# A change to a kernel

A Trainium2 kernel in raw Bass. Each change is traced through the code before it is run; then its result is given, and at the end why.

## The inputs

From the reference program:

~~~python
kernel_name = 'mk_decoder_preln_d4_seqx_r4_55d34e'
~~~

The reference program's inputs, by name, type and shape:

~~~text
x: float32 [8, 100, 256]
ctx_1024: float32 [8, 361, 256]
ctxb_2048x8: float32 [8, 361, 8]
mask_Bx1x1xS2_if1: int32 [8, 1, 1, 361]
mask_BxSxS2_bk0: bool [8, 100, 361]
L0_attn_w_q: float32 [16, 64, 256]
L0_attn_w_k: float32 [16, 64, 256]
L0_attn_w_v: float32 [16, 64, 256]
L0_attn_w_o: float32 [1024, 256]
L0_xattn_Wq: float32 [256, 256]
L0_xattn_bq: float32 [256]
L0_xattn_Wk: float32 [256, 256]
L0_xattn_bk: float32 [256]
L0_xattn_Wv: float32 [256, 256]
L0_xattn_bv: float32 [256]
L0_xattn_Wo: float32 [256, 256]
L0_xattn_bo: float32 [256]
L0_ffn_Ws1: float32 [256, 128]
L0_ffn_Ws2: float32 [128, 256]
L0_ffn_W1: float32 [8, 256, 128]
L0_ffn_W2: float32 [8, 128, 256]
L0_ffn_Wr: float32 [256, 8]
L1_attn_Wq: float32 [256, 256]
L1_attn_bq: float32 [256]
L1_attn_Wk: float32 [256, 256]
L1_attn_bk: float32 [256]
L1_attn_Wv: float32 [256, 256]
L1_attn_bv: float32 [256]
L1_attn_Wo: float32 [256, 256]
L1_attn_bo: float32 [256]
L1_xattn_Wq: float32 [256, 256]
L1_xattn_bq: float32 [256]
L1_xattn_Wk: float32 [256, 256]
L1_xattn_bk: float32 [256]
L1_xattn_Wv: float32 [256, 256]
L1_xattn_bv: float32 [256]
L1_xattn_Wo: float32 [256, 256]
L1_xattn_bo: float32 [256]
L1_ffn_gate_w: float32 [256, 8]
L1_ffn_gate_b: float32 [8]
L1_ffn_w1: float32 [8, 256, 1024]
L1_ffn_b1: float32 [8, 1024]
L1_ffn_w2: float32 [8, 1024, 256]
L1_ffn_b2: float32 [8, 256]
L1_ffn_ws1: float32 [256, 1024]
L1_ffn_bs1: float32 [1024]
L1_ffn_ws2: float32 [1024, 256]
L1_ffn_bs2: float32 [256]
L2_attn_delta: float32 [256, 2, 1]
L2_attn_alpha: float32 [256, 2, 1]
L2_attn_beta: float32 [256, 2, 1]
L2_attn_gamma: float32 [256, 2]
L2_attn_omega: float32 [256]
L2_xattn_Wq: float32 [256, 256]
L2_xattn_Wkv: float32 [512, 256]
L2_xattn_Wout: float32 [256, 256]
L2_ffn_Wr: float32 [8, 256]
L2_ffn_W1: float32 [8, 256, 1024]
L2_ffn_W2: float32 [8, 1024, 256]
L3_attn_q_c: float32 [64, 256]
L3_attn_beta: float32 [16]
L3_attn_Wq: float32 [256, 256]
L3_attn_bq: float32 [256]
L3_attn_Wk: float32 [256, 256]
L3_attn_bk: float32 [256]
L3_attn_Wv: float32 [256, 256]
L3_attn_bv: float32 [256]
L3_attn_Wo: float32 [256, 256]
L3_attn_bo: float32 [256]
L3_xattn_Wq: float32 [256, 256]
L3_xattn_Wk: float32 [256, 256]
L3_xattn_Wv: float32 [256, 256]
L3_xattn_Wo: float32 [256, 256]
L3_xattn_bo: float32 [256]
L3_ffn_Wg: float32 [256, 256]
L3_ffn_bg: float32 [256]
L3_ffn_We: float32 [8, 256, 256]
L3_ffn_be: float32 [8, 256]
~~~

## The kernel

This version passes the check below. Parts that the changes do not touch are left out, as marked.

~~~python
from contextlib import ExitStack
import numpy as np
import concourse.bass as bass
from concourse import mybir
B, S, E = 8, 100, 256
P = 128
KC = E // P
SKV = 361
CH = 121
NCH = 3
PADKV = CH * NCH
LAST = SKV - CH * (NCH - 1)
# ... lines 13 to 22 left out
class Net:
    def __init__(self, nc, ctx, dram):
        self.nc, self.ctx, self.dram = nc, ctx, dram
        self.x = ctx.enter_context(nc.sbuf_tensor("x", [S, B, E], F32))
        self.ident = ctx.enter_context(nc.sbuf_tensor("ident", [P, P], F32))
# ... lines 28 to 31 left out
        self.wide = ctx.enter_context(nc.psum_tensor("wide", [P, 4, 512], F32))
        self.turned = ctx.enter_context(nc.psum_tensor("turned", [P, 2, 512], F32))
        self.summed = ctx.enter_context(nc.psum_tensor("summed", [P, 2, 512], F32))
# ... lines 35 to 106 left out
def l0_attn(net):
    nc, dram = net.nc, net.dram
    H, D, G = 16, 64, 4
    HD = H * D
    MC = HD // P
    PER = MC // 2
    NG = H // G
# ... lines 114 to 131 left out
    with ExitStack() as ctx:
        def sb(name, shape, dt=F32):
            return ctx.enter_context(nc.sbuf_tensor("l0a_" + name, shape, dt))
        wq, wk, wv = (sb(n, [P, KC, HD]) for n in ("wq", "wk", "wv"))
        wo = sb("wo", [P, MC, E])
        causal = sb("causal", [S, S])
        pairs = [(wq[:], dram["l0a_wq"]), (wk[:], dram["l0a_wk"]), (wv[:], dram["l0a_wv"]),
                 (wo[:], dram["l0a_wo"]), (causal[:], dram["causal"])]
# ... lines 140 to 143 left out
        v1 = sb("v1", [S, 2, H, D + 1])
# ... lines 145 to 148 left out
        rs = sb("rs", [S, H])
        y = sb("y", [S, 2, H, D])
        yt = sb("yt", [P, MC, S])
        sem = {n: net.sem("l0a_" + n) for n in (
            "loaded", "var_ready", "std_ready", "xn_ready", "side_psum", "side_done0", "side_done1",
            "s_psum", "s_ready", "p_ready", "pt_psum", "pt_ready", "y_psum", "y_ready")}
        side_done = (sem["side_done0"], sem["side_done1"])
        scored, side, turned, summed = net.wide[:, 0:2, :], net.wide[:, 2:4, :], net.turned, net.summed
# ... lines 157 to 175 left out
        with nc.Block() as block:
# ... lines 177 to 180 left out
            def _(pe):
# ... lines 182 to 205 left out
                            pe.wait_ge(sem["y_ready"], (b + 1) * NG)
# ... lines 207 to 224 left out
                def weigh(b, n, g, slot):
                    if g == 0:
                        wait_read(pe, "v0", b)
                        wait_read(pe, "v1", b)
                    pe.wait_ge(sem["pt_ready"], n + 1)
                    if not isinstance(n, int) or n >= 2:
                        pe.wait_ge(sem["y_ready"], n - 1)
                    for j in range(G):
                        last = pe.matmul(summed[0:S, g % 2, j * (D + 1):(j + 1) * (D + 1)], pt[:, g % 2, j, :],
                                         v1[:, slot, first_head(g) + 2 * j, :], start=True, stop=True)
                    last.then_inc(sem["y_psum"], 1)
                def step(b, slot, g):
# ... lines 237 to 267 left out
            def _(act):
# ... lines 269 to 285 left out
                        act.wait_ge(sem["y_psum"], n - 1)
                    act.activation(pt[:, g % 2], turned[0:S, g % 2, 0:G * S].rearrange("s (j t) -> s j t", j=G), ACT.Copy).then_inc(sem["pt_ready"], 1)
                def step(b, slot, g):
# ... lines 289 to 309 left out
            def _(dve):
# ... lines 311 to 322 left out
                def shift(n, g):
# ... lines 324 to 326 left out
                    one = sc[:, g % 2]
# ... lines 328 to 334 left out
                def divide(n, g, slot):
                    dve.wait_ge(sem["y_psum"], n + 1)
                    got = summed[0:S, g % 2, 0:G * (D + 1)].rearrange("s (j d) -> s j d", j=G)
                    dve.reciprocal(rs[:, g * G:(g + 1) * G].unsqueeze(2), got[:, :, D:D + 1])
                    dve.drain()
                    dve.tensor_tensor(y[:, slot, first_head(g):first_head(g) + 2 * G - 1:2, :], got[:, :, 0:D],
                                      rs[:, g * G:(g + 1) * G].unsqueeze(2).broadcast_to([S, G, D]), ALU.mult).then_inc(sem["y_ready"], 1)
                def step(b, slot, g):
                    n = b * NG + g
                    if has("xt", b) and g == 0:
                        normalise(dve, net, xn[:], b + 1).then_inc(sem["xn_ready"], 1)
                    shift(n, g)
                    for place in range(3):
                        for what in TIMETABLE[g][place]:
                            if has(what, b) and what in BY_VECTOR:
                                piece(what, b + 1 if what in FRONT else b - 1, 1 - slot)
                        if place == 1 and (not isinstance(n, int) or n >= 2):
                            divide(n - 2, (g - 2) % NG, slot if g >= 2 else 1 - slot)
# ... lines 353 to 366 left out
def cross_attn(net, name, H, rope=False, biases=False, mask=None, gate=False):
    nc, dram = net.nc, net.dram
    D = E // H
    HP = P // D
# ... lines 371 to 375 left out
    V = 32 if upright else D + 1
# ... lines 377 to 381 left out
    with ExitStack() as ctx:
        def sb(n, shape, dt=F32):
            return ctx.enter_context(nc.sbuf_tensor(name + "_" + n, shape, dt))
        w = {n: sb(n, [P, KC, E]) for n in ("wq", "wk", "wv", "wo")}
        pairs = [(w[n][:], dram[name + "_" + n]) for n in w]
        headmask = sb("headmask", [P, HP])
        pairs.append((headmask[:], dram[f"headmask{D}"]))
        bo = None
# ... lines 390 to 393 left out
        if name + "_bo" in dram:
            bo = sb("bo", [P, E])
# ... lines 396 to 408 left out
        if mask:
            words = sb("words", [S, 2, dram[mask[0]].shape[-1]], I32)
            bias = sb("bias", [S, 2, SKV])
# ... lines 412 to 416 left out
        qm = sb("qm", [P, 2, KC, HP, S])
        kt = sb("kt", [P, 2, KC, PADKV])
        v1 = sb("v1", [CH, 2, NCH, H, V])
# ... lines 420 to 422 left out
        rs = sb("rs", [S, H])
        y = sb("y", [S, H, D])
        if upright:
            sums = sb("sums", [P, H // 4, S])
        yt = sb("yt", [P, KC, S])
        delta = sb("delta", [S, E])
        mark = sb("mark", [1, 1])
        sem = {n: net.sem(name + "_" + n) for n in (
            "loaded", "ctx0", "ctx1", "mask_used", "var_ready", "std_ready", "cleared", "gate_sum", "gate_ready", "xn_ready",
            "side_psum", "side_done", "front_ready", "s_psum", "m_ready", "p_ready", "pt_psum", "pt_even", "pt_odd",
            "y_psum", "y_ready", "q_ready", "qm_ready")}
        side, summed = net.summed[:, 1, :], net.summed[:, 0, :]
        wide, turned = net.wide, net.turned
# ... lines 436 to 449 left out
                engine.wait_ge(sem["y_psum"], g - 1)
# ... lines 451 to 467 left out
        with nc.Block() as block:
# ... lines 469 to 487 left out
            def _(pe):
# ... lines 489 to 523 left out
                        pe.wait_ge(sem["y_ready"], b + 1)
# ... lines 525 to 528 left out
                            pe.wait_ge(sem["y_ready"], b + 1)
# ... lines 530 to 546 left out
                def weigh(b, g, h, slot):
                    pe.wait_ge(pt_ready[h % 2], b * (H // 2) + h // 2 + 1)
                    if h == 0 and (not isinstance(b, int) or b >= 1):
                        pe.wait_ge(sem["y_ready"], b)
                    for c in range(NCH):
                        if upright:
                            last = pe.matmul(summed[(h % 4) * V:(h % 4 + 1) * V, (h // 4) * S:(h // 4 + 1) * S], v1[:, slot, c, h, :],
                                             pt[:, h % 4, c, :], start=c == 0, stop=c == NCH - 1)
                        else:
                            last = pe.matmul(summed[0:S, h * V:(h + 1) * V], pt[:, h % 4, c, :], v1[:, slot, c, h, :],
                                             start=c == 0, stop=c == NCH - 1)
                    last.then_inc(sem["y_psum"], 1)
                def step(b, slot, i):
# ... lines 560 to 562 left out
                        pe.wait_ge(sem["qm_ready"], b + 1)
# ... lines 564 to 593 left out
            def _(act):
# ... lines 595 to 617 left out
                def take(b):
                    act.wait_ge(sem["y_psum"], (b + 1) * H)
                    act.activation(sums[:], summed[:, 0:H // 4 * S].rearrange("p (a s) -> p a s", s=S), ACT.Copy).then_inc(sem["y_ready"], 1)
                def step(b, slot, i):
# ... lines 622 to 640 left out
            def _(pool):
                def by_head(b, slot, first):
                    pool.wait_ge(sem["q_ready"], b + 1)
                    for m in range(KC):
                        last = pool.tensor_tensor(qm[:, slot, m], qt[:, m, :].unsqueeze(1).broadcast_to([P, HP, S]),
                                                  headmask[:].unsqueeze(2).broadcast_to([P, HP, S]), ALU.mult)
                    last.then_inc(sem["qm_ready"], 1)
# ... lines 648 to 655 left out
            def _(dve):
# ... lines 657 to 670 left out
                def piece(what, n, b, slot):
# ... lines 672 to 703 left out
                    elif what in ("v0", "v1"):
                        dve.wait_ge(sem["side_psum"], n + 1)
                        for c in (0, 1) if what == "v0" else (2,):
                            rows = CH if c < NCH - 1 else LAST
                            got = side[0:rows, (c % 2) * E:(c % 2 + 1) * E].rearrange("s (h d) -> s h d", h=H)
# ... lines 709 to 738 left out
                def divide(bank):
                    got = bank.rearrange("s (h d) -> s h d", h=H)
                    dve.reciprocal(rs[:].unsqueeze(2), got[:, :, D:D + 1])
                    dve.drain()
                    return dve.tensor_tensor(y[:], got[:, :, 0:D], rs[:].unsqueeze(2).broadcast_to([S, H, D]), ALU.mult)
                def divide_batch(b):
                    dve.wait_ge(sem["y_psum"], (b + 1) * H)
                    divide(summed[0:S, 0:H * V]).then_inc(sem["y_ready"], 1)
                def step(b, slot, i):
# ... lines 748 to 778 left out
def cross_attn16(net, name, rope=False, biases=False, key_mask=False, gate=False, load=False):
    nc, dram = net.nc, net.dram
    H, D, V, Q = 16, 16, 32, 4
    NQ = H // Q
    QUADS = B * NQ
    SCALE = D ** -0.5
    R = 32
# ... lines 786 to 791 left out
    with ExitStack() as ctx:
        def sb(n, shape, dt=F32):
            return ctx.enter_context(nc.sbuf_tensor(name + "_" + n, shape, dt))
# ... lines 795 to 797 left out
        keys_pairs, values_pairs, pairs = [(w["wk"][:], dram[name + "_wk"])], [(w["wv"][:], dram[name + "_wv"])], []
# ... lines 799 to 814 left out
        bo = None
        if name + "_bo" in dram:
            bo = sb("bo", [S, E])
# ... lines 818 to 830 left out
        sums = both[:].rearrange("p a k b s -> p (a k b s)").rearrange("p (b g s) -> p b g s", b=B, g=NQ)
# ... lines 832 to 835 left out
        v1 = sb("v1", [CH, B, NCH, H, V])
        mx = sb("mx", [S, 2, P])
        rs = sb("rs", [S, 2, H])
        y = sb("y", [S, 2, H, D])
        yt = sb("yt", [P, 2, KC, S])
        delta = sb("delta", [S, 2, E])
        sem = {n: net.sem(name + "_" + n) for n in (
            "wk_loaded", "wv_loaded", "loaded", "var_ready", "std_ready", "gate_sum", "gate_ready", "ones_ready", "q4_clear", "kt_clear", "mask_ready",
            "unit_psum", "unit0_free", "unit1_free", "unit2_free", "unit3_free", "xn_ready", "xt_ready", "kraw_ready", "qraw_ready",
            "v_psum", "v_ready", "k_ready", "q_ready", "kt0_spread", "kt1_spread", "kt2_spread", "kt3_spread", "q0_spread", "q1_spread", "mask_spread",
            "s_psum", "m_ready", "mt_psum", "q2_ready", "t_even", "t_odd", "p_ready", "w_psum", "sums_ready",
            "back_psum", "y_ready", "yt_psum", "yt_ready", "out_psum", "out_done")}
# ... lines 848 to 851 left out
        wide, weighed = net.wide, net.summed[:, 0, :]
# ... lines 853 to 867 left out
        unit = {what: u for u, what in enumerate(order)}
# ... lines 869 to 873 left out
        with nc.Block() as block:
# ... lines 875 to 907 left out
            def _(pe):
                def project(what):
# ... lines 910 to 968 left out
                def weigh(n):
                    b, g = n // NQ, n % NQ
                    pe.wait_ge(sem["p_ready"], Q * (n + 1))
                    if g == 0 and b >= 1:
                        pe.wait_ge(sem["sums_ready"], b)
                    for c in range(NCH):
                        for j in range(Q):
                            i = TURN[j]
                            last = pe.matmul(weighed[i * V:(i + 1) * V, g * S:(g + 1) * S], v1[0:rows_of(c), b, c, Q * g + i, :],
                                             pt[0:rows_of(c), (Q * n + j) % 8, c, :], start=c == 0, stop=c == NCH - 1)
                    last.then_inc(sem["w_psum"], 1)
                def back(b):
                    pe.wait_ge(sem["sums_ready"], b + 1)
                    if b >= 2:
                        pe.wait_ge(sem["y_ready"], b - 1)
                    for g in range(NQ):
                        last = pe.transpose(wide[0:S, b % 2, g * P:(g + 1) * P], sums[:, b, g, :], net.ident[:])
                    last.then_inc(sem["back_psum"], 1)
                def turn_y(b):
                    pe.wait_ge(sem["y_ready"], b + 1)
                    if b >= 2:
                        pe.wait_ge(sem["yt_ready"], b - 1)
                    for k in range(KC):
                        last = pe.transpose(wide[:, 2 + b % 2, k * S:(k + 1) * S], y[:, b % 2].rearrange("s h d -> s (h d)")[:, k * P:(k + 1) * P], net.ident[0:S, 0:S])
                    last.then_inc(sem["yt_psum"], 1)
                def project_y(b):
                    pe.wait_ge(sem["yt_ready"], b + 1)
                    if b >= 2:
                        pe.wait_ge(sem["out_done"], b - 1)
                    for k in range(KC):
                        last = pe.matmul(net.turned[0:S, b % 2, 0:E], yt[:, b % 2, k, :], w["wo"][:, k, :], start=k == 0, stop=k == KC - 1)
                    last.then_inc(sem["out_psum"], 1)
# ... lines 1001 to 1055 left out
            def _(act):
# ... lines 1057 to 1093 left out
                            act.wait_ge(sem["w_psum"], n - 1)
                        act.activation(pt[:, h % 8], scored[h % 3][0:CH, 0:NCH * S].rearrange("s (c t) -> s c t", c=NCH), ACT.Exp).then_inc(sem["p_ready"], 1)
                def take(b):
                    act.wait_ge(sem["w_psum"], (b + 1) * NQ)
                    act.activation(sums[:, b], weighed[:, 0:NQ * S].rearrange("p (a s) -> p a s", s=S), ACT.Copy).then_inc(sem["sums_ready"], 1)
                def copy_yt(b):
                    act.wait_ge(sem["yt_psum"], b + 1)
                    if b >= 2:
                        act.wait_ge(sem["out_psum"], b - 1)
                    act.activation(yt[:, b % 2], wide[:, 2 + b % 2, 0:KC * S].rearrange("p (k s) -> p k s", k=KC), ACT.Copy).then_inc(sem["yt_ready"], 1)
# ... lines 1104 to 1129 left out
            def _(dve):
# ... lines 1131 to 1146 left out
                def values(b):
                    dve.wait_ge(sem["v_psum"], b + 1)
                    for c0, n in ((0, 2), (2, 1)):
                        rows = rows_of(c0)
                        got = v_bank[c0 // 2][0:rows, b % 2, 0:n * E].rearrange("s (c h d) -> s c h d", c=n, h=H)
# ... lines 1152 to 1231 left out
                def got(b):
                    return wide[0:S, b % 2, 0:H * V].rearrange("s (h d) -> s h d", h=H)
                def invert(b):
                    dve.wait_ge(sem["back_psum"], b + 1)
                    dve.reciprocal(rs[:, b % 2].unsqueeze(2), got(b)[:, :, D:D + 1])
                def divide(b):
                    if b >= 2:
                        dve.wait_ge(sem["yt_psum"], b - 1)
                    dve.tensor_tensor(y[:, b % 2], got(b)[:, :, 0:D], rs[:, b % 2].unsqueeze(2).broadcast_to([S, H, D]), ALU.mult).then_inc(sem["y_ready"], 1)
                def add_bias(b):
                    dve.wait_ge(sem["out_psum"], b + 1)
                    dve.tensor_tensor(delta[:, b % 2], net.turned[0:S, b % 2, 0:E], bo[:], ALU.add).then_inc(sem["out_done"], 1)
                def add(b):
                    if bo is not None:
                        dve.tensor_tensor(net.x[:, b, :], net.x[:, b, :], delta[:, b % 2], ALU.add)
                    else:
                        dve.wait_ge(sem["out_psum"], b + 1)
                        dve.tensor_tensor(net.x[:, b, :], net.x[:, b, :], net.turned[0:S, b % 2, 0:E], ALU.add).then_inc(sem["out_done"], 1)
# ... lines 1250 to 1267 left out
def top_two_vector(dve, net, t, gap_ready, exp_ready, both=None, both_ready=None):
# ... lines 1269 to 1302 left out
def l0_ffn(net):
# ... lines 1304 to 1308 left out
    with ExitStack() as ctx:
        def sb(n, shape, dt=F32):
            return ctx.enter_context(nc.sbuf_tensor("l0f_" + n, shape, dt))
# ... lines 1312 to 1329 left out
        banks = [summed[0:S, 0, 0:E], summed[0:S, 1, 0:E], turned[0:S, 0, 0:E], turned[0:S, 1, 0:E]]
        w_loaded = [sem[f"w{i}"] for i in range(SLOTS)]
        with nc.Block() as block:
            @block.sync
            def _(sp):
# ... lines 1335 to 1340 left out
                with sp.Fori(1, ROUNDS) as r:
                    for slot in range(SLOTS):
                        sp.wait_ge(sem["y_psum"], (SLOTS * (r - 1) + slot + 1) * B)
                        load_expert(SLOTS * r + slot, slot)
            @block.tensor
            def _(pe):
# ... lines 1347 to 1369 left out
                with pe.Fori(0, ROUNDS) as r:
                    first_layer(r, 0)
                    for slot in range(SLOTS):
# ... lines 1373 to 1376 left out
                        for b in range(B):
                            pe.wait_ge(sem["y_added"], e * B + b + 1)
                            pe.matmul(banks[b % 4], hidden[:, slot, b * S:(b + 1) * S], w2[:, slot, :],
                                      start=True, stop=True).then_inc(sem["y_psum"], 1)
            @block.scalar
            def _(act):
                norm_stats_scalar(act, net, sem["var_ready"], sem["std_ready"])
                for b in range(B):
                    act.wait_ge(sem["xt_psum"], b + 1)
                    act.activation(xt[:, :, b * S:(b + 1) * S], turned[:, b % 2, 0:KC * S].rearrange("p (k s) -> p k s", k=KC),
                                   ACT.Copy).then_inc(sem["xt_ready"], 1)
                act.wait_ge(sem["gap_ready"], 1)
                act.activation(t.exp[:], t.gap[:], ACT.Exp).then_inc(sem["exp_ready"], 1)
                act.drain()
                act.activation(relu[0:1, 0, 0:1], t.exp[0:1, 0, :], ACT.Copy).then_inc(sem["h_ready"], 2)
                act.drain()
                with act.Fori(0, ROUNDS) as r:
                    for slot in range(SLOTS):
                        for half in range(2):
# ... lines 1396 to 1398 left out
                            act.activation(hidden[:, slot, half * HALF:(half + 1) * HALF], relu[:, half, :], ACT.Square).then_inc(sem["h_ready"], 1)
            @block.vector
            def _(dve):
# ... lines 1402 to 1414 left out
                dve.tensor_tensor(part[:], t.hot[0][:], t.prob[0][:].broadcast_to([S, B, NE]), ALU.mult)
                dve.tensor_tensor(t.hot[1][:], t.hot[1][:], t.prob[1][:].broadcast_to([S, B, NE]), ALU.mult)
# ... lines 1417 to 1420 left out
                dve.memset(part[0:1, 0, 0:1], 0.0).then_inc(sem["y_added"], len(banks))
                dve.drain()
                with dve.Fori(0, ROUNDS) as r:
                    for slot in range(SLOTS):
                        e = SLOTS * r + slot
                        dve.tensor_copy(weight[:], combine[:, e, :])
                        dve.drain()
                        for b in range(B):
                            dve.wait_ge(sem["y_psum"], e * B + b + 1)
                            dve.scalar_tensor_tensor(out=net.x[:, b, :], in0=banks[b % 4], scalar=weight[:, b:b + 1],
                                                     in1=net.x[:, b, :], op0=ALU.mult, op1=ALU.add).then_inc(sem["y_added"], 1)
                        dve.drain()
# ... lines 1433 to 1447 stand in the diff
        xn = sb("xn", [S, 2, E])
        xt = sb("xt", [P, KC, B, S])
        qk = sb("qk", [S, B, 2 * E])
# ... lines 1451 to 1481 stand in the diff
                load_weights(sp, net, pairs, sem["loaded"])
            @block.tensor
            def _(pe):
                def turn_x(b, slot, first):
                    pe.wait_ge(sem["xn_ready"], b + 1)
                    if not first:
                        pe.wait_ge(sem["xt_ready"], b - 1)
                    for k in range(KC):
                        last = pe.transpose(turned[:, slot, k * S:(k + 1) * S], xn[:, slot, k * P:(k + 1) * P], net.ident[0:S, 0:S])
# ... lines 1491 to 1493 left out
                for b in range(B):
                    pe.wait_ge(sem["xt_ready"], b + 1)
                    if b >= 2:
                        pe.wait_ge(sem["qkv_ready"], b - 1)
                    for w, out in ((wqk, wide[0:S, b % 2, :]), (wv, wide[0:S, 2 + b % 2, 0:E])):
                        for k in range(KC):
                            last = pe.matmul(out, xt[:, k, b, :], w[:, k, :], start=k == 0, stop=k == KC - 1)
# ... lines 1501 to 1556 stand in the diff
                def copy_xt(b, slot, first):
                    act.wait_ge(sem["xt_psum"], b + 1)
                    act.activation(xt[:, :, bass.ds(b, 1), :].rearrange("p k o s -> p k (o s)"),
                                   turned[:, slot, 0:KC * S].rearrange("p (k s) -> p k s", k=KC), ACT.Copy).then_inc(sem["xt_ready"], 1)
                by_pairs(act, B, copy_xt)
                with act.Fori(0, B) as b:
                    act.wait_ge(sem["qkv_ready"], b + 1)
# ... lines 1564 to 1611 stand in the diff
                def normal(b, slot, first):
                    if not first:
                        dve.wait_ge(sem["xt_psum"], b - 1)
                    normalise(dve, net, xn[:, slot, :], b).then_inc(sem["xn_ready"], 1)
                def take(b, slot, first):
                    dve.wait_ge(sem["qkv_psum"], b + 1)
                    dve.tensor_tensor(qk[:, bass.ds(b, 1), :].rearrange("s o n -> s (o n)"), wide[0:S, slot, :], bqk[:], ALU.add)
                    dve.tensor_tensor(v1[:, bass.ds(b, 1), :, 0:D].rearrange("s o h d -> s (o h) d"),
                                      wide[0:S, 2 + slot, 0:E].rearrange("s (h d) -> s h d", h=H),
                                      bv[:].rearrange("s (h d) -> s h d", h=H), ALU.add).then_inc(sem["qkv_ready"], 1)
                by_pairs(dve, B, normal)
                dve.wait_ge(sem["loaded"], n_loaded)
                by_pairs(dve, B, take)
                with dve.Fori(0, B) as b:
                    dve.wait_ge(sem["sq_ready"], b + 1)
                    last = dve.tensor_reduce(norm[:, b, :], sq[:, b, :].rearrange("s (h d) -> s h d", d=D), X_AX, ALU.add)
                dve.drain()
                dve.memset(delta[0:1, 0:1], 0.0).then_inc(sem["sum_ready"], 1)
                dve.wait_ge(sem["root_ready"], 1)
                dve.tensor_scalar(norm[:], norm[:], 1e-8, None, ALU.add)
                dve.drain()
# ... lines 1633 to 1683 stand in the diff
    F = 1024
    FC = F // P
    TOP = 2
    RT = 2
    CR = RT * S
    MOST = B * S // CR
# ... lines 1690 to 1694 left out
    with ExitStack() as ctx:
        def sb(n, shape, dt=F32):
            return ctx.enter_context(nc.sbuf_tensor("l1f_" + n, shape, dt))
# ... lines 1698 to 1723 left out
        place = sb("place", [S, TOP, B])
# ... lines 1725 to 1730 left out
        back = sb("back", [S, TOP * B, E])
# ... lines 1732 to 1751 left out
        with nc.Block() as block:
            @block.sync
            def _(sp):
# ... lines 1755 to 1757 left out
                with sp.Fori(0, NT) as n:
                    sp.dma_start(sorted_x.rearrange("(n r s) d -> n s r d", r=RT, s=S)[n],
                                 zeros[:].unsqueeze(1).broadcast_to([S, RT, E])).then_inc(sem["cleared"], 16)
# ... lines 1761 to 1767 left out
            def _(pool):
                def load_pack(n):
                    pool.indirect_dma_start(out=pack[:, n % 2, :], out_offset=None, in_=dram["l1f_pack"],
                                            in_offset=bass.IndirectOffsetOnAxis(ap=packi[:, n:n + 1], axis=0)).then_inc(w_loaded[n % 2], 16)
                    pool.indirect_dma_start(out=b2[:, n % 2, :], out_offset=None, in_=dram["l1f_b2"],
                                            in_offset=bass.IndirectOffsetOnAxis(ap=experti[:, n:n + 1], axis=0)).then_inc(w_loaded[n % 2], 16)
# ... lines 1774 to 1782 left out
                for n in range(2, NT):
                    pool.wait_ge(sem["y_ready"], n - 1)
# ... lines 1785 to 1947 left out
def l2_attn(net):
    nc, dram = net.nc, net.dram
    N = 2
    with ExitStack() as ctx:
        def sb(n, shape, dt=F32):
            return ctx.enter_context(nc.sbuf_tensor("l2a_" + n, shape, dt))
# ... lines 1954 to 2043 left out
def l2_ffn(net):
# ... lines 2045 to 2047 left out
    TOP = 2
# ... lines 2049 to 2052 left out
    with ExitStack() as ctx:
        def sb(n, shape, dt=F32):
            return ctx.enter_context(nc.sbuf_tensor("l2f_" + n, shape, dt))
# ... lines 2056 to 2070 left out
        place = sb("place", [S, TOP, B])
# ... lines 2072 to 2076 left out
        back = sb("back", [S, TOP * B, E])
# ... lines 2078 to 2231 left out
def l3_attn(net):
    nc, dram = net.nc, net.dram
    H, D, C, T = 16, 16, 64, B
# ... lines 2235 to 2245 left out
    with ExitStack() as ctx:
        def sb(n, shape, dt=F32):
            return ctx.enter_context(nc.sbuf_tensor("l3a_" + n, shape, dt))
        wqk, wv, wo = sb("wqk", [P, KC, 2 * E]), sb("wv", [P, KC, E]), sb("wo", [P, KC, E])
        bqk, bv, bo = sb("bqk", [S, 2 * E]), sb("bv", [S, E]), sb("bo", [S, E])
# ... lines 2251 to 2261 left out
        qk = sb("qk", [S, T, 2 * E])
# ... lines 2263 to 2277 left out
        delta = sb("delta", [S, E])
# ... lines 2279 to 2286 left out
        with nc.Block() as block:
# ... lines 2288 to 2390 left out
            def _(pool):
# ... lines 2392 to 2408 left out
                def weigh(t):
# ... lines 2410 to 2430 left out
            def _(dve):
# ... lines 2432 to 2442 left out
                def take(t):
                    one = qk[:, t, :]
# ... lines 2445 to 2456 left out
                def scores(t):
                    n, at = t + 1, pairs_before(t)
                    dve.tensor_tensor(small[:, 0:n, :], qk[:, 0:n, E:2 * E], qk[:, t, 0:E].unsqueeze(1).broadcast_to([S, n, E]), ALU.mult)
                    dve.drain()
                    last = dve.tensor_reduce(score[:, at:at + n, :], small[:, 0:n, :].rearrange("s t (h d) -> s t h d", h=H), X_AX, ALU.add)
                    if t == T - 1:
                        last.then_inc(sem["scored"], 1)
                    dve.drain()
# ... lines 2465 to 2472 left out
                def shift(t):
                    one = ex[:, t % 2]
# ... lines 2475 to 2503 left out
                def add(t):
                    dve.drain()
                    dve.wait_ge(sem["out_psum"], t + 1)
                    dve.tensor_tensor(delta[:], summed[0:S, t % 2, 0:E], bo[:], ALU.add).then_inc(sem["added"], 1)
                    dve.drain()
                    dve.tensor_tensor(net.x[:, t, :], net.x[:, t, :], delta[:], ALU.add)
# ... lines 2510 to 2520 left out
def l3_ffn(net):
    nc, dram = net.nc, net.dram
    BANKS = NE * E // 512
    with ExitStack() as ctx:
        def sb(n, shape, dt=F32):
            return ctx.enter_context(nc.sbuf_tensor("l3f_" + n, shape, dt))
# ... lines 2527 to 2545 left out
        with nc.Block() as block:
# ... lines 2547 to 2586 left out
            def _(act):
                norm_stats_scalar(act, net, sem["var_ready"], sem["std_ready"])
                def copy_xt(b, slot, first):
                    act.wait_ge(sem["xt_psum"], b + 1)
                    act.activation(xt[:, :, bass.ds(b, 1), :].rearrange("p k o s -> p k (o s)"),
                                   turned[:, slot, 0:KC * S].rearrange("p (k s) -> p k s", k=KC), ACT.Copy).then_inc(sem["xt_ready"], 1)
                by_pairs(act, B, copy_xt)
                for b in range(B):
                    act.wait_ge(sem["top_ready"], b + 1)
                    act.activation(ex[:, b, :], lg[:, b, :], ACT.Exp, bias=ntop[:, b, :], accum_out=sm[:, b, :]).then_inc(sem["ex_ready"], 1)
                act.wait_ge(sem["ht_psum"], 1)
                act.activation(hot_t[:].rearrange("e (a b) s -> e a (b s)", a=2), turned[0:NE, :, 0:4 * S], ACT.Copy).then_inc(sem["ht_ready"], 1)
            @block.vector
            def _(dve):
# ... lines 2601 to 2627 left out
                dve.tensor_tensor(hot[:], expert[:].broadcast_to([S, B, NE]), iota[:], ALU.is_equal).then_inc(sem["hot_ready"], 1)
                dve.drain()
                def choose(b, slot, first):
                    one = acc[:, slot, :]
                    dve.wait_ge(sem["b_psum"], b + 1)
                    dve.tensor_copy(one, summed[0:S, slot, 0:E]).then_inc(sem["b_read"], 1)
# ... lines 2634 to 2648 left out
def more_layouts(a, d, wide, col):
# ... lines 2650 to 2678 left out
    d["l3a_bqk"] = np.concatenate([a["L3_attn_bq"], a["L3_attn_bk"]])
# ... lines 2680 to 2683 left out
    blocks = np.zeros((H, D, H, C), np.float32)
# ... lines 2685 to 2687 left out
    d["l3a_qc"] = np.stack([blocks[m * half:(m + 1) * half, :, m * half:(m + 1) * half].reshape(P, half * C) for m in range(KC)], axis=1)
# ... lines 2689 to 2713 left out
def _layouts(a):
    def wide(w):
        return w.reshape(-1, P, w.shape[-1]).transpose(1, 0, 2)
    def col(b):
        return b.reshape(-1, P).T
    d = {"x": a["x"], "ident": np.eye(P, dtype=np.float32)}
    d["causal"] = np.where(np.arange(S)[:, None] < np.arange(S)[None, :], np.float32(NEG), np.float32(0))
    d["ctxt"] = a["ctx_1024"].transpose(0, 2, 1).reshape(B, KC, P, SKV).transpose(0, 2, 1, 3)
# ... lines 2722 to 2727 stand in the diff
    for k, n in (("l0x", "L0_xattn"), ("l1x", "L1_xattn")):
        for m in "qkvo":
            d[f"{k}_w{m}"] = wide(a[f"{n}_W{m}"])
        for m in "qk":
            d[f"{k}_b{m}"] = col(a[f"{n}_b{m}"])
        for m in "vo":
# ... lines 2734 to 2741 left out
    bits = np.zeros((B, S, -(-SKV // 4) * 4), np.bool_)
    bits[:, :, 0:SKV] = a["mask_BxSxS2_bk0"]
    d["query_mask"] = bits.view(np.int32)
    D = 16
    r = np.arange(P) % D
    inv = (1.0 / np.float32(10000.0) ** (np.arange(0, D, 2, dtype=np.float32) / np.float32(D))).astype(np.float32)
    angle = (np.arange(SKV, dtype=np.float32)[None, :] * inv[r % (D // 2)][:, None]).astype(np.float32)
    d["rope_cos"], d["rope_sin"] = np.cos(angle), np.sin(angle)
    swap = np.zeros((P, P), np.float32)
# ... lines 2751 to 2754 left out
    rows = np.minimum(np.arange(PADKV), SKV - 1)
    d["energy"] = a["ctxb_2048x8"][:, rows].reshape(B * NCH, CH, 8).transpose(1, 0, 2)
    more_layouts(a, d, wide, col)
    return {k: np.ascontiguousarray(v) for k, v in d.items()}
def kernel(**inputs):
# ... lines 2760 to 2762 left out
    arrays = {k + "_dram": v for k, v in _layouts({k: np.asarray(v) for k, v in inputs.items()}).items()}
# ... lines 2764 to 2768 left out
~~~

## The check

Each version is built for the chip and then run in the instruction-level simulator with its race detector on. The run must end, and the outputs must be finite and agree with the reference within bounds. A version can fail by a data race, a semaphore race, a deadlock, NaN or inf, wrong values, a read of memory that it has not written, or a refusal by the build. The simulator fills memory that was never written with NaN and refuses most reads of bytes that still belong to an earlier tile.

## Change 1, to the kernel above

~~~diff
--- before.py
+++ after.py
@@ -1433,15 +1433,15 @@
 @sublayer
 def l1_attn(net):
     nc, dram = net.nc, net.dram
-    H, D, G = 16, 16, 4
-    HP, NG = P // D, H // G
+    H, D, V, Q, R = 16, 16, 32, 4, 32
+    NQ = H // Q
     with ExitStack() as ctx:
         def sb(n, shape, dt=F32):
             return ctx.enter_context(nc.sbuf_tensor("l1a_" + n, shape, dt))
         wqk, wv, wo = sb("wqk", [P, KC, 2 * E]), sb("wv", [P, KC, E]), sb("wo", [P, KC, E])
         bqk, bv, bo = sb("bqk", [S, 2 * E]), sb("bv", [S, E]), sb("bo", [S, E])
-        headmask = sb("headmask", [P, HP])
-        pairs = [(wqk[:], dram["l1a_wqk"]), (wv[:], dram["l1a_wv"]), (wo[:], dram["l1a_wo"]), (headmask[:], dram["headmask16"]),
+        headmask = sb("headmask", [P, 2])
+        pairs = [(wqk[:], dram["l1a_wqk"]), (wv[:], dram["l1a_wv"]), (wo[:], dram["l1a_wo"]), (headmask[:], dram["headmask2"]),
                  (bqk[:], dram["l1a_bqk"].partition_broadcast(S)), (bv[:], dram["l1a_bv"].partition_broadcast(S)),
                  (bo[:], dram["l1a_bo"].partition_broadcast(S))]
         n_loaded = 16 * len(pairs)
@@ -1451,31 +1451,24 @@
         sq = sb("sq", [S, B, 2 * E])
         unit = sb("unit", [S, 2 * E])
         norm = sb("norm", [S, B, 2 * H])
-        qkt = sb("qkt", [P, 2 * KC, S])
-        km = sb("km", [P, KC, HP, S])
-        v1 = sb("v1", [S, B, H, D + 1])
+        qkt = sb("qkt", [P, 2, 2 * KC, S])
+        qm = sb("qm", [P, 2, KC, 2, S])
+        v1 = sb("v1", [S, B, H, V])
         shift = sb("shift", [S, 1])
-        num, den, wt = sb("num", [S, H, S]), sb("den", [S, H, S]), sb("wt", [S, H, S])
+        num, den = sb("num", [S, Q, NQ, S]), sb("den", [S, Q, NQ, S])
+        wt = sb("wt", [S, 2, Q, NQ, S])
+        sums = sb("sums", [P, 2, NQ, S])
         rs = sb("rs", [S, H])
-        y = sb("y", [S, H, D])
-        yt = sb("yt", [P, KC, S])
+        y = sb("y", [S, 2, H, D])
+        yt = sb("yt", [P, 2, KC, S])
         delta = sb("delta", [S, E])
         sem = {n: net.sem("l1a_" + n) for n in (
             "loaded", "var_ready", "std_ready", "xn_ready", "xt_psum", "xt_ready", "qkv_psum", "qkv_ready", "sq_ready", "sum_ready",
-            "root_ready", "qk_ready", "qkt_psum", "qkt_ready", "heads0_ready", "heads1_ready", "cos_psum", "den_ready", "wt_ready", "y_psum", "y_ready",
-            "yt_psum", "yt_ready", "out_psum")}
+            "root_ready", "qk_ready", "qkt_psum", "qkt_ready", "qm_ready", "cos_psum", "den_ready", "wt_ready", "w_psum", "sums_ready",
+            "back_psum", "y_ready", "yt_psum", "yt_ready", "out_psum", "out_done")}
         wide, turned, summed = net.wide, net.turned, net.summed
-        def in_order(engine, step):
-            step(0)
-            with engine.Fori(1, B - 2) as b:
-                step(b)
-            step(B - 2)
-            step(B - 1)
-        def exists(b):
-            return not isinstance(b, int) or 0 <= b < B
-        def by_head(engine, m):
-            return engine.tensor_tensor(km[:, m], qkt[:, KC + m, :].unsqueeze(1).broadcast_to([P, HP, S]),
-                                        headmask[:].unsqueeze(2).broadcast_to([P, HP, S]), ALU.mult)
+        def bank_and_place(h):
+            return (h % 8) // 2, 2 * (h // 8) + h % 2
         with nc.Block() as block:
             @block.sync
             def _(sp):
@@ -1501,56 +1494,70 @@
                     last.then_inc(sem["qkv_psum"], 1)
                 def turn_qk(b):
                     pe.wait_ge(sem["qk_ready"], b + 1)
+                    if b >= 1:
+                        pe.wait_ge(sem["qkt_ready"], b)
                     for c in range(2 * KC):
                         last = pe.transpose(turned[:, 0, c * S:(c + 1) * S],
                                             unit[:, c * P:(c + 1) * P], net.ident[0:S, 0:S])
                     last.then_inc(sem["qkt_psum"], 1)
-                def cosines(b, g):
-                    if g % (NG // KC) == 0:
-                        pe.wait_ge(sem[f"heads{g // (NG // KC)}_ready"], b + 1)
-                    for j in range(G):
-                        h = g * G + j
-                        last = pe.matmul(wide[0:S, g, j * S:(j + 1) * S], km[:, h // HP, h % HP, :], qkt[:, h // HP, :],
-                                         start=True, stop=True)
-                    last.then_inc(sem["cos_psum"], 1)
-                def weigh(b, g):
-                    if g == 0 and exists(b - 1):
+                def cosines(b, pair):
+                    if pair == 0:
+                        pe.wait_ge(sem["qm_ready"], b + 1)
+                    if b >= 1:
+                        pe.wait_ge(sem["wt_ready"], Q * (b - 1) + 2 * pair + 2)
+                    for g in range(NQ):
+                        for i in (2 * pair, 2 * pair + 1):
+                            last = pe.matmul(wide[0:S, i, g * S:(g + 1) * S], qkt[R * i:R * (i + 1), b % 2, KC + g // 2, :],
+                                             qm[R * i:R * (i + 1), b % 2, g // 2, g % 2, :], start=True, stop=True)
+                            if g == NQ - 1:
+                                last.then_inc(sem["cos_psum"], 1)
+                def weigh(b):
+                    pe.wait_ge(sem["wt_ready"], Q * (b + 1))
+                    if b >= 1:
+                        pe.wait_ge(sem["sums_ready"], b)
+                    for g in range(NQ):
+                        for j in range(Q):
+                            i, place = bank_and_place(Q * g + j)
+                            last = pe.matmul(summed[j * V:(j + 1) * V, 0, g * S:(g + 1) * S], v1[:, b, Q * g + j, :], wt[:, b % 2, i, place, :],
+                                             start=True, stop=True)
+                    last.then_inc(sem["w_psum"], 1)
+                def back(b):
+                    pe.wait_ge(sem["sums_ready"], b + 1)
+                    if b >= 1:
                         pe.wait_ge(sem["y_ready"], b)
-                    pe.wait_ge(sem["wt_ready"], b * NG + g + 1)
-                    for h in range(g * G, g * G + G):
-                        last = pe.matmul(summed[0:S, 0, h * (D + 1):(h + 1) * (D + 1)], wt[:, h, :],
-                                         v1[:, bass.ds(b, 1), h, :].rearrange("s o d -> s (o d)"), start=True, stop=True)
-                    if g == NG - 1:
-                        last.then_inc(sem["y_psum"], 1)
+                    for g in range(NQ):
+                        last = pe.transpose(turned[0:S, 1, g * P:(g + 1) * P], sums[:, b % 2, g, :], net.ident[:])
+                    last.then_inc(sem["back_psum"], 1)
                 def turn_y(b):
                     pe.wait_ge(sem["y_ready"], b + 1)
+                    if b >= 1:
+                        pe.wait_ge(sem["out_done"], b)
                     for k in range(KC):
-                        last = pe.transpose(turned[:, 1, k * S:(k + 1) * S],
-                                            y[:].rearrange("s h d -> s (h d)")[:, k * P:(k + 1) * P], net.ident[0:S, 0:S])
+                        last = pe.transpose(summed[:, 1, k * S:(k + 1) * S],
+                                            y[:, b % 2].rearrange("s h d -> s (h d)")[:, k * P:(k + 1) * P], net.ident[0:S, 0:S])
                     last.then_inc(sem["yt_psum"], 1)
                 def project(b):
                     pe.wait_ge(sem["yt_ready"], b + 1)
                     for k in range(KC):
-                        last = pe.matmul(summed[0:S, 1, 0:E], yt[:, k, :], wo[:, k, :], start=k == 0, stop=k == KC - 1)
+                        last = pe.matmul(summed[0:S, 1, E:2 * E], yt[:, b % 2, k, :], wo[:, k, :], start=k == 0, stop=k == KC - 1)
                     last.then_inc(sem["out_psum"], 1)
-                def step(b):
-                    for g in range(NG):
-                        weigh(b, g)
-                        if exists(b + 1):
-                            cosines(b + 1, g)
-                        if exists(b - 1) and g == 0:
-                            turn_y(b - 1)
-                        if exists(b - 1) and g == 2:
-                            project(b - 1)
-                    if exists(b + 2):
+                turn_qk(0)
+                turn_qk(1)
+                for b in range(B + 3):
+                    if b < B:
+                        cosines(b, 0)
+                    if 2 <= b <= B + 1:
+                        back(b - 2)
+                    if b < B:
+                        cosines(b, 1)
+                    if 1 <= b <= B:
+                        weigh(b - 1)
+                    if b >= 3:
+                        project(b - 3)
+                    if 2 <= b <= B + 1:
+                        turn_y(b - 2)
+                    if b + 2 < B:
                         turn_qk(b + 2)
-                turn_qk(0)
-                for g in range(NG):
-                    cosines(0, g)
-                turn_qk(1)
-                in_order(pe, step)
-                turn_y(B - 1)
-                project(B - 1)
             @block.scalar
             def _(act):
                 norm_stats_scalar(act, net, sem["var_ready"], sem["std_ready"])
@@ -1564,48 +1571,54 @@
                     act.activation(sq[:, b, :], qk[:, b, :], ACT.Square).then_inc(sem["sq_ready"], 1)
                 act.wait_ge(sem["sum_ready"], 1)
                 act.activation(norm[:], norm[:], ACT.Sqrt).then_inc(sem["root_ready"], 1)
+                act.preload_act_table_set("natural_log_exp_and_others")
                 def copy_qkt(b):
                     act.wait_ge(sem["qkt_psum"], b + 1)
-                    act.activation(qkt[:], turned[:, 0, 0:2 * KC * S].rearrange("p (k s) -> p k s", k=2 * KC), ACT.Copy).then_inc(sem["qkt_ready"], 1)
-                def logarithm(b, g):
-                    act.wait_ge(sem["cos_psum"], b * NG + g + 1)
-                    act.activation(den[:, g * G:(g + 1) * G, :], wide[0:S, g, 0:G * S].rearrange("s (j t) -> s j t", j=G),
-                                   ACT.Ln, bias=shift[:], scale=-1.0)
-                def scores(groups):
+                    if b >= 2:
+                        act.wait_ge(sem["cos_psum"], Q * (b - 1))
+                    act.activation(qkt[:, b % 2], turned[:, 0, 0:2 * KC * S].rearrange("p (k s) -> p k s", k=2 * KC), ACT.Copy).then_inc(sem["qkt_ready"], 1)
+                def scores(b, pair):
+                    banks = (2 * pair, 2 * pair + 1)
+                    act.wait_ge(sem["cos_psum"], Q * b + 2 * pair + 2)
+                    if b >= 1:
+                        act.wait_ge(sem["wt_ready"], Q * (b - 1) + 2 * pair + 2)
+                    for i in banks:
+                        act.activation(den[:, i], wide[0:S, i, 0:NQ * S].rearrange("s (j t) -> s j t", j=NQ), ACT.Ln, bias=shift[:], scale=-1.0)
+                    for i in banks:
+                        act.activation(num[:, i], wide[0:S, i, 0:NQ * S].rearrange("s (j t) -> s j t", j=NQ), ACT.Square, bias=1.0)
                     act.drain()
-                    for g in groups:
-                        got = wide[0:S, g, 0:G * S].rearrange("s (j t) -> s j t", j=G)
-                        one = den[:, g * G:(g + 1) * G, :]
-                        act.activation(num[:, g * G:(g + 1) * G, :], got, ACT.Square, bias=1.0)
-                        act.activation(one, one, ACT.Exp, scale=-1.0).then_inc(sem["den_ready"], 1)
+                    for i in banks:
+                        act.activation(den[:, i], den[:, i], ACT.Exp, scale=-1.0).then_inc(sem["den_ready"], 1)
                 def copy_yt(b):
                     act.wait_ge(sem["yt_psum"], b + 1)
-                    act.activation(yt[:], turned[:, 1, 0:KC * S].rearrange("p (k s) -> p k s", k=KC), ACT.Copy).then_inc(sem["yt_ready"], 1)
-                def step(b):
-                    for g in range(NG):
-                        if exists(b + 1):
-                            logarithm(b + 1, g)
-                        if exists(b - 1) and g == 0:
-                            copy_yt(b - 1)
-                        if exists(b + 2) and g == NG - 1:
-                            copy_qkt(b + 2)
-                        if exists(b + 1) and g % 2:
-                            scores((g - 1, g))
+                    if b >= 2:
+                        act.wait_ge(sem["out_psum"], b - 1)
+                    act.activation(yt[:, b % 2], summed[:, 1, 0:KC * S].rearrange("p (k s) -> p k s", k=KC), ACT.Copy).then_inc(sem["yt_ready"], 1)
                 copy_qkt(0)
-                for g in range(NG):
-                    logarithm(0, g)
                 copy_qkt(1)
-                scores(range(NG))
-                in_order(act, step)
-                copy_yt(B - 1)
+                for b in range(B + 3):
+                    if b < B:
+                        scores(b, 0)
+                    if b >= 3:
+                        copy_yt(b - 3)
+                    if b < B:
+                        scores(b, 1)
+                    if b + 2 < B:
+                        copy_qkt(b + 2)
             @block.gpsimd
             def _(pool):
                 pool.wait_ge(sem["loaded"], n_loaded)
-                with pool.Fori(0, B) as b:
+                for b in range(B):
                     pool.wait_ge(sem["qkt_ready"], b + 1)
-                    by_head(pool, 1).then_inc(sem["heads1_ready"], 1)
+                    if b >= 2:
+                        pool.wait_ge(sem["cos_psum"], Q * (b - 1))
+                    for m in range(KC):
+                        last = pool.tensor_tensor(qm[:, b % 2, m], qkt[:, b % 2, m, :].unsqueeze(1).broadcast_to([P, 2, S]),
+                                                  headmask[:].unsqueeze(2).broadcast_to([P, 2, S]), ALU.mult)
+                    last.then_inc(sem["qm_ready"], 1)
             @block.vector
             def _(dve):
+                dve.memset(v1[:, :, :, D + 1:V], 0.0)
                 dve.memset(v1[:, :, :, D:D + 1], 1.0)
                 dve.memset(shift[:], 1.1)
                 norm_stats_vector(dve, net, sem["var_ready"], sem["std_ready"])
@@ -1633,51 +1646,52 @@
                 dve.reciprocal(norm[:], norm[:])
                 dve.drain()
                 def shorten(b):
-                    if not (isinstance(b, int) and b == 0):
+                    if b >= 1:
                         dve.wait_ge(sem["qkt_psum"], b)
-                    dve.tensor_tensor(unit[:].rearrange("s (h d) -> s h d", d=D), qk[:, bass.ds(b, 1), :].rearrange("s o (h d) -> s (o h) d", d=D),
-                                      norm[:, bass.ds(b, 1), :].rearrange("s o h -> s (o h)").unsqueeze(2).broadcast_to([S, 2 * H, D]),
-                                      ALU.mult).then_inc(sem["qk_ready"], 1)
-                def lower_heads(b):
-                    dve.wait_ge(sem["qkt_ready"], b + 1)
-                    by_head(dve, 0).then_inc(sem["heads0_ready"], 1)
-                def weights(b, groups):
-                    for g in groups:
-                        dve.wait_ge(sem["den_ready"], b * NG + g + 1)
-                        dve.tensor_tensor(wt[:, g * G:(g + 1) * G, :], den[:, g * G:(g + 1) * G, :], num[:, g * G:(g + 1) * G, :],
-                                          ALU.mult).then_inc(sem["wt_ready"], 1)
+                    dve.tensor_tensor(unit[:].rearrange("s (h d) -> s h d", d=D), qk[:, b, :].rearrange("s (h d) -> s h d", d=D),
+                                      norm[:, b, :].unsqueeze(2).broadcast_to([S, 2 * H, D]), ALU.mult).then_inc(sem["qk_ready"], 1)
+                def weights(b, pair):
+                    if b >= 2:
+                        dve.wait_ge(sem["w_psum"], b - 1)
+                    for i in (2 * pair, 2 * pair + 1):
+                        dve.wait_ge(sem["den_ready"], Q * b + i + 1)
+                        dve.tensor_tensor(wt[:, b % 2, i], den[:, i], num[:, i], ALU.mult).then_inc(sem["wt_ready"], 1)
+                def take(b):
+                    dve.wait_ge(sem["w_psum"], b + 1)
+                    if b >= 2:
+                        dve.wait_ge(sem["back_psum"], b - 1)
+                    dve.tensor_copy(sums[:, b % 2], summed[:, 0, 0:NQ * S].rearrange("p (g s) -> p g s", g=NQ)).then_inc(sem["sums_ready"], 1)
                 def divide(b):
-                    dve.wait_ge(sem["y_psum"], b + 1)
-                    got = summed[0:S, 0, 0:H * (D + 1)].rearrange("s (h d) -> s h d", h=H)
+                    dve.wait_ge(sem["back_psum"], b + 1)
+                    if b >= 2:
+                        dve.wait_ge(sem["yt_psum"], b - 1)
+                    got = turned[0:S, 1, 0:H * V].rearrange("s (h d) -> s h d", h=H)
                     dve.tensor_scalar(rs[:].unsqueeze(2), got[:, :, D:D + 1], 1e-6, None, ALU.add)
                     dve.drain()
                     dve.reciprocal(rs[:], rs[:])
                     dve.drain()
-                    dve.tensor_tensor(y[:], got[:, :, 0:D], rs[:].unsqueeze(2).broadcast_to([S, H, D]), ALU.mult).then_inc(sem["y_ready"], 1)
+                    dve.tensor_tensor(y[:, b % 2], got[:, :, 0:D], rs[:].unsqueeze(2).broadcast_to([S, H, D]), ALU.mult).then_inc(sem["y_ready"], 1)
                 def add(b):
                     dve.wait_ge(sem["out_psum"], b + 1)
-                    dve.tensor_tensor(delta[:], summed[0:S, 1, 0:E], bo[:], ALU.add)
+                    dve.tensor_tensor(delta[:], summed[0:S, 1, E:2 * E], bo[:], ALU.add).then_inc(sem["out_done"], 1)
                     dve.drain()
                     dve.tensor_tensor(net.x[:, b, :], net.x[:, b, :], delta[:], ALU.add)
-                    dve.drain()
-                def step(b):
-                    if exists(b + 2):
+                shorten(0)
+                shorten(1)
+                for b in range(B + 3):
+                    if 2 <= b <= B + 1:
+                        divide(b - 2)
+                    if b < B:
+                        weights(b, 0)
+                    if 1 <= b <= B:
+                        take(b - 1)
+                    if b + 2 < B:
                         shorten(b + 2)
-                    if exists(b + 1):
-                        weights(b + 1, range(NG // 2))
-                    if exists(b - 1):
-                        add(b - 1)
-                    divide(b)
-                    if exists(b + 2):
-                        lower_heads(b + 2)
-                    if exists(b + 1):
-                        weights(b + 1, range(NG // 2, NG))
-                for b in range(2):
-                    shorten(b)
-                    lower_heads(b)
-                weights(0, range(NG))
-                in_order(dve, step)
-                add(B - 1)
+                    if b >= 3:
+                        add(b - 3)
+                    if b < B:
+                        weights(b, 1)
+                dve.drain()
 @sublayer
 def l1_ffn(net):
     nc, dram = net.nc, net.dram
@@ -2722,6 +2736,7 @@
     for D in (16, 64):
         d[f"headmask{D}"] = (np.arange(P)[:, None] // D == np.arange(P // D)[None, :]).astype(np.float32)
     d["maskone"] = (np.arange(P)[:, None] % 32 == 17).astype(np.float32)
+    d["headmask2"] = ((np.arange(P)[:, None] % 32) // 16 == np.arange(2)[None, :]).astype(np.float32)
     for n in ("q", "k", "v"):
         d["l0a_w" + n] = wide(a["L0_attn_w_" + n].reshape(-1, E).T)
     d["l0a_wo"] = wide(a["L0_attn_w_o"])
~~~

### Trace

1. Hunks in order.
- Header: H, D, V, Q, R = 16, 16, 32, 4, 32 and NQ = 4. `headmask` becomes [P,2], loaded from `headmask2`.
- Buffers: `qkt`, `qm`, `wt`, `sums`, `y`, `yt` get two slots. `v1` widens to 32 columns per head. `num` and `den` are laid out by bank. New semaphores are `qm_ready`, `w_psum`, `sums_ready`, `back_psum`, `out_done`. The names `heads0_ready`, `heads1_ready`, `y_psum` go.
- PE: row-tiled `cosines`, column-tiled `weigh`, new `back`. `turn_y` moves to `summed` bank 1 columns 0:200, `project` to columns 256:512.
- ACT: table preload, paired `scores`, static loop.
- Pool: builds all of `qm`.
- DVE: zero fill of `v1`, new `take`, static loop, some drains removed.
- `_layouts`: adds `headmask2`.

2. Head mapping. Head h lies in chunk h//8 at partitions 16(h%8). For h = 11: chunk 1, partitions 48..63, row group 1, half 1. `bank_and_place(11)` gives (1, 3). `cosines` with g = 3, i = 1 reads `qkt[32:64, slot, KC+1, :]` and `qm[32:64, slot, 1, 1, :]`. `headmask2` selects (p%32)//16 == 1, which is 48..63. The result lies in `wide` bank 1, columns 300:400, place 3. The mapping agrees.

3. Orientation. `cosines` has keys stationary and masked queries moving, so the output is [key, query], as before. `weigh` has `v1` [S,32] stationary and `wt` [key, query] moving, giving [32, query] at partitions 32j. `back` turns [128,100] to [100,128] at column 128g, so head 4g+j starts at 32(4g+j). `divide` views `turned[0:S, 1, 0:512]` as 16 by 32 and takes column 16 as the sum. Correct.

4. Is any part of `sums` unwritten? `weigh` writes j = 0..3 over 32 partitions each and g = 0..3 over 100 columns. The rows for columns 17..31 come from `dve.memset(v1[:, :, :, D + 1:V], 0.0)`, column 16 from the 1.0 memset, and 0..15 from `take` in the projection phase. All 128 partitions are finite. These DVE writes precede `wt_ready`, on which PE waits, with drains between.

5. Row tiles. The Trainium skill's PSUM page warns that different row tiles must not write one bank at once. Row group i goes only to `wide` bank i, and pair members alternate between two banks. The other PE work runs in `summed` or `turned`. Full-row projections used `wide` earlier, but `qm_ready` follows `qk_ready`, which follows DVE's reads of those projections. In `weigh`, four column tiles share a bank, each with the same 100 contraction rows; that page permits different column tiles. Starts 0, 32, 64, 96 are legal, and each group is a single start/stop matmul.

6. `wide` reuse. `cosines(b, pair)` waits `wt_ready >= 4(b-1)+2*pair+2`. For b = 1, pair 0 this is 2, meaning `weights(0,0)` finished both banks. Those followed `den_ready`, posted by Exp after the Ln and Square reads of both banks. Pair 1 needs 4. For b = 7 the values are 26 and 28. ACT waits `cos_psum >= 4b+2*pair+2`, and each pair posts exactly two increments, in PE order. So neither engine enters a bank still in use.

7. `den`, `num`, `wt`. ACT's wait on the same `wt_ready` value covers overwriting `den` and `num`. Ln and Exp on `den` are separated by `act.drain()`, which also finishes Square before `den_ready`. `wt` slot b%2 is overwritten after `w_psum >= b-1`, hence after `weigh(b-2)`.

8. `qkt` and `qm`. `copy_qkt(2)` waits `cos_psum >= 4`, so `cosines(0)` is over. Pool's read of slot 0 is over too, since `cosines(0)` waited `qm_ready >= 1`. Pool for b = 2 waits the same 4 before rewriting `qm`. `turn_qk(b)` waits `qkt_ready >= b`, closing `turned` bank 0. `shorten(b)` waits `qkt_psum >= b`, protecting single `unit`.

9. Could `summed` bank 1 collide? It has four users. `turn_y(b)` waits `out_done >= b`, so DVE's read in `add(b-1)` is over. `copy_yt(b)` waits `yt_psum >= b+1`. `project(b)` waits `yt_ready >= b+1`, after ACT's read. `add(b)` waits `out_psum >= b+1`. The next PE write there is `turn_y(b+1)`, which waits on that `add`. It is a strict chain, so the shared bank stays exclusive. The start flag of `project` clears bits only, not data.

10. Remaining banks. `weigh(b)` waits `sums_ready >= b`, posted by `take(b-1)`. `back(b)` waits `y_ready >= b`, posted by the last DVE read of `turned` bank 1. `sums` slots wait `back_psum >= b-1`, `y` slots `yt_psum >= b-1`, `yt` slots `out_psum >= b-1`. Each names exactly the reader two batches back.

11. Deadlock, first trips. PE `turn_qk(0)`, `turn_qk(1)` pair with `shorten` and `copy_qkt`. At b = 0 `cosines(0)` gives ACT 2, then 4; DVE posts `wt_ready` 4 and `shorten(2)`; PE `turn_qk(2)` follows. At b = 1 PE needs 2 and 4, then `weigh(0)`; DVE `take(0)` follows `weights(1,0)`. At b = 2 `cosines(2,0)` needs `wt_ready` 6, then `back(0)` needs `sums_ready` 1. DVE `divide(0)` needs that `back`, both met. `cosines(2,1)` needs 8, posted at trip 1.

12. Middle trip, b = 3. PE runs `back(1)`, `cosines(3,1)` (12), `weigh(2)` (12), then `project(0)` needing `yt_ready` 1. ACT reaches `copy_yt(0)` after `scores(3,0)`. DVE does `divide(1)`, `weights(3,0)`, `take(2)`, `shorten(5)` with `qkt_psum` 5 from trip 2, then `add(0)`. That releases `turn_y(1)`, and `turn_qk(5)` has `qk_ready` 6. No cycle.

13. Tail. b = 8: `weigh(7)`, `take(7)`. b = 9: `back(7)`, `divide(7)`, `project(6)`, `add(6)`, then `turn_y(7)` with `out_done` 7. b = 10: `copy_yt(7)`, `project(7)`, `add(7)`. All eight batches complete.

14. Removed drains on DVE. `add` still drains between writing and reading `delta`. At b = 10 `add(7)` writes `delta` right after the x update of `add(6)` that reads it, with only a wait between. That is write after read on one engine. By the skill's VectorE page, the next op does not start until the pipe empties, and its stale cases are reads after writes. `divide` keeps both drains. A final `dve.drain()` covers x.

15. Operands. Pool's `tensor_tensor` uses SBUF only, shape [P,2,S] throughout. `take` reads one PSUM input. `headmask2` is written in `_layouts` under the name loaded. `act.preload_act_table_set` names a set that the ScalarE page lists as holding exp and ln; Square and Copy are cheap filler. Its builder rule is not printed. Space: listed tiles form roughly 113 KB per partition, far under 208 KiB. The allocator behind `net.sem` is left out; the net growth is two names.

16. Weighing. No ordering gap, cycle or index error appears. The riskiest new access is `turn_y` in `summed` bank 1 beside the output read, closed by `pe.wait_ge(sem["out_done"], b)`. Residual doubt lies with the preload call and the `delta` rewrite at the tail. The forecast is a pass.

Verdict before the run: it passes the check (chance of passing: 85 in 100).

### Result

The version failed with a data race.

~~~text
RaceCondition: Single-core race (core 0)
WRITE(l1a_delta) without proper synchronization with prior op READ(l1a_delta) which is DVE instruction #748, but this WRITE is only synchronized with DVE instructions through #747.
Prior Instruction I-6321 : DVE TensorTensor out=[dt.float32@x_set+1536:[[2048, 100], [1, 256]]] in=[dt.float32@x_set+1536:[[2048, 100], [1, 256]], dt.float32@l1a_delta_set:[[256, 100], [1, 256]]] op=AluOpType.add 
Current Instruction I-6323 : DVE TensorTensor wait:S[l1a_out_psum]>=8 out=[dt.float32@l1a_delta_set:[[256, 100], [1, 256]]] in=[dt.float32@summed_set+768:[[1024, 100], [1, 256]], dt.float32@l1a_bo_set:[[256, 100], [1, 256]]] op=AluOpType.add  update:S[l1a_out_done]++1
~~~

## Trying a fix

The message names two DVE instructions on `l1a_delta`: I-6321, the x update that reads it (#748), and I-6323, which rewrites it after `l1a_out_psum>=8`, synchronized only through #747. Step 14 names this pair but wrongly clears it. The wait is for `project(7)`, so I-6323 is `add(7)` at b = 10 and I-6321 is `add(6)` at b = 9. That chain passes through `turn_y(7)`, whose `out_done` 7 comes from `add(6)`'s `delta` write, before the x update. Earlier trips run `divide`, with drains, between adds; b = 10 does not. The change set this off by deleting the `dve.drain()` after the x update in `add`. A repair can finish that read before the rewrite; restoring the drain covers every trip without a second slot. `rs` is safe: `back(b)` waits for `y_ready`.

~~~diff
--- before.py
+++ after.py
@@ -1677,4 +1677,5 @@
                     dve.drain()
                     dve.tensor_tensor(net.x[:, b, :], net.x[:, b, :], delta[:], ALU.add)
+                    dve.drain()
                 shorten(0)
                 shorten(1)
~~~

Each `add` now ends with its x update complete, so `add(7)` can rewrite `delta` only after `add(6)` has read it. The drain takes no space, changes no semaphore count and adds no wait on another engine, so it cannot form a cycle. The reported instruction stands in the last trip, with the other engines' batches finished. A wrong value, or a later fault that the race hid, is the remaining risk; a pass is likely. Chance of passing: 92 in 100.

The patched version passed the check.

The run confirms that the drain closes the reported race and that no later failure was hidden behind it; the patched version was not run on a chip. It cures the fault, with more order than the fault needs: it puts the removed drain back in all eight adds, though only the pair `add(6)`, `add(7)` lacked one. The final `dve.drain()` now directly follows the one in `add(7)` and could go.

## Why change 1 failed

Rule, from the message and the passing patch: between two DVE instructions, a write needs a drain or a semaphore that covers the earlier one's read of the same bytes. Before the change, the drain that closed `add` gave that cover.

Chip harm is unclear: the Trainium skill's VectorE page says that the next op waits for the pipe to empty, then that an op not held starts earlier, and the stale cases it measures are reads after writes.

The trace in hindsight. Step 14 reached the exact place, then excused the pair because the page's "stale cases are reads after writes". That takes measured cases of read after write as a ruling on write after read, and passes over the page's statement that an op not held starts earlier.

The diff pointed the other way: it removes a drain from the end of `add`. The step also stopped at "only a wait between" without following that wait back to the increment it rests on.

Step 16 kept the pair as residual doubt, yet stated that no ordering gap appears, which is false, and forecast a pass.

The semaphore values in steps 6 to 12 hold on a recount.

To carry over. When a change removes a drain that ended a DVE helper with a single buffer, look in every trip, and above all in the last ones, where the other helpers drop out, for a read that no drain or semaphore parts from the next write. A wait there counts only if its chain starts at or after that read.
